# Second attention layer: low f16 halves of the negative-branch values Vn moved from the vector engine to GpSimd, interleaved with the gather of sparse tiles

A Trainium2 kernel in raw Bass, reviewed for correctness before it was run.

## The reference

~~~python
import numpy as np
import jax
import jax.numpy as jnp
def _softmax(x, axis=-1):
    return jax.nn.softmax(x, axis=axis)
def _gelu(x):
    return jax.nn.gelu(x, approximate=True)
def _silu(x):
    return jax.nn.silu(x)
def _sigmoid(x):
    return jax.nn.sigmoid(x)
def _layernorm(x, axis=-1, eps=1e-5):
    m = jnp.mean(x, axis=axis, keepdims=True)
    v = jnp.var(x, axis=axis, keepdims=True)
    return (x - m) / jnp.sqrt(v + eps)
def _scatter_add(tgt, idx, src, axis=0):
    return tgt.at[idx].add(src)
def _segment_sum(src, seg, n):
    return jax.ops.segment_sum(src, seg, n)
kernel_name = 'mk_adj_preln_d2_adj_256_02dfce'
def setup_inputs(seed: int = 0):
    np.random.seed(seed)
    _w = jnp.asarray
    def _rec_inputs():
        import jax
        import jax.numpy as jnp
        _gk = jax.random.key(seed)
        x = -0.000929 + 1 * jax.random.normal(jax.random.fold_in(_gk, 1), (8192, 256), jnp.float32)
        _a = jax.random.bernoulli(jax.random.fold_in(_gk, 2), 0.000488281, (8192, 8192))
        _a = jnp.logical_or(_a, jnp.swapaxes(_a, -1, -2))
        _a = jnp.logical_or(_a, jnp.eye(8192, dtype=bool))
        adj = _a.astype(jnp.int32)
        return x, adj
    x, adj = _rec_inputs()
    def _L0_gnn_setup():
        import jax, jax.numpy as jnp
        import numpy as np
        NEG_INF = -1000000000.0
        LEAKY_SLOPE = 0.2
        key = jax.random.key(seed)
        k1, k2, k3, k4 = jax.random.split(key, 4)
        N, F_IN, F_OUT = (4096, 256, 256)
        h = jax.random.normal(k1, (N, F_IN), dtype=jnp.float32)
        adj = jax.random.randint(k2, (N, N), 0, 2, dtype=jnp.int32)
        W = jax.random.normal(k3, (F_IN, F_OUT), dtype=jnp.float32) / np.sqrt(F_IN)
        a = jax.random.normal(k4, (2 * F_OUT,), dtype=jnp.float32) / np.sqrt(2 * F_OUT)
        return {'h': h, 'adj': adj, 'W': W, 'a': a}
    _L0_gnn_all = _L0_gnn_setup()
    _L0_gnn_in = {k: v for k, v in _L0_gnn_all.items() if k in ('W', 'a', )}
    del _L0_gnn_all
    def _L1_gnn_setup():
        import jax, jax.numpy as jnp
        import numpy as np
        N, D = (8192, 256)
        NEG_BIG = -9000000000000000.0
        key = jax.random.key(seed)
        k1, k2, k3 = jax.random.split(key, 3)
        h = jax.random.normal(k1, (N, D), dtype=jnp.float32)
        adj = jax.random.randint(k2, (N, N), 0, 2, dtype=jnp.int32)
        bound = np.sqrt(6.0 / (2 * D + 1)).astype(np.float32)
        a = jax.random.uniform(k3, (2 * D, 1), dtype=jnp.float32, minval=-bound, maxval=bound)
        return {'h': h, 'adj': adj, 'a': a}
    _L1_gnn_all = _L1_gnn_setup()
    _L1_gnn_in = {k: v for k, v in _L1_gnn_all.items() if k in ('a', )}
    del _L1_gnn_all
    return {
        "x": x,
        "adj": adj,
        "L0_gnn_W": _L0_gnn_in["W"],
        "L0_gnn_a": _L0_gnn_in["a"],
        "L1_gnn_a": _L1_gnn_in["a"],
    }
def reference(x, adj, L0_gnn_W, L0_gnn_a, L1_gnn_a):
    import jax
    import jax.numpy as jnp
    def _L0_gnn_ref(h, adj, W, a):
        import jax, jax.numpy as jnp
        import numpy as np
        NEG_INF = -1000000000.0
        LEAKY_SLOPE = 0.2
        Wh = h @ W
        F_OUT = Wh.shape[1]
        e_left = Wh @ a[:F_OUT]
        e_right = Wh @ a[F_OUT:]
        e = e_left[:, None] + e_right[None, :]
        e = jnp.where(adj == 0, jnp.float32(NEG_INF), e)
        attention = jax.nn.softmax(e, axis=1)
        h_prime = attention @ Wh
        return jax.nn.leaky_relu(h_prime, negative_slope=LEAKY_SLOPE)
    def _L1_gnn_ref(h, adj, a):
        import jax, jax.numpy as jnp
        import numpy as np
        N, D = (8192, 256)
        NEG_BIG = -9000000000000000.0
        d = h.shape[1]
        h1 = h @ a[:d]
        h2 = h @ a[d:]
        e = jax.nn.leaky_relu(h1 + h2.T, negative_slope=0.01)
        attention = jnp.where(adj > 0, e, NEG_BIG)
        attention = jax.nn.softmax(attention, axis=1)
        return attention @ h
    h = jnp.maximum(_layernorm(x, axis=-1), 0.0)
    x = x + _L0_gnn_ref(h, adj, L0_gnn_W, L0_gnn_a)
    h = jnp.maximum(_layernorm(x, axis=-1), 0.0)
    x = x + _L1_gnn_ref(h, adj, L1_gnn_a)
    return x
_drawn_inputs = setup_inputs
def setup_inputs(seed=0):
    import zlib
    import numpy as np
    out = dict(_drawn_inputs(seed))
    spreads = {}
    factors = {}
    for name, (base, spread) in spreads.items():
        noise = np.random.default_rng([zlib.crc32(name.encode()), seed]).standard_normal(out[name].shape)
        drawn = base * np.exp(spread * noise) if base else spread * noise
        out[name] = jnp.asarray(drawn.astype(out[name].dtype))
    for name, factor in factors.items():
        out[name] = (out[name] * factor).astype(out[name].dtype)
    return out
~~~

## The kernel before

This version passed the check below.

Parts that the change does not touch are left out, as marked.

~~~python
import concourse.bass as bass
from concourse import mybir
from contextlib import ExitStack
def two_layer_graph_attention(nc, x, adj, w0, a0, a1, pack_w, key_w, key_pos, ident, out):
    f32, f16 = mybir.dt.float32, mybir.dt.float16
    bf16, u16, i32 = mybir.dt.bfloat16, mybir.dt.uint16, mybir.dt.int32
    ALU = mybir.AluOpType
    ACT = mybir.ActivationFunctionType
    AX = mybir.AxisListType
    RMAX = bass.bass_isa.ReduceOp.max
    P = 128
    N, D = x.shape
    T = N // P
    EPS = 1e-5
    SLOPE0 = 0.2
    SLOPE1 = 0.01
    VS = 2048.0
    BITS = 16
    WPB = P // BITS
    ROW = D + 2
    DV = D + 1
    Q = 4
    QC = N // Q
    QB = QC // P
    XC = 8
    XB = 4
    LAG = 6
    UN = 8
    NPK = 4
    PKL = 3
    NX = 4
    SP0 = T // 2
    NS = T - SP0
    KW = 8
    KPB = P // KW
    NK = N // KW
    SLOTS = 24
    ROUNDS = 3
    pk_d = nc.dram_tensor("packed_adj", (T, P, T * WPB), u16).ap()
    x1_d = nc.dram_tensor("x_after_layer0", (T, P, D), f32).ap()
    h_d = nc.dram_tensor("h_of_layer1", (T, P, ROW), f32).ap()
    h1_d = nc.dram_tensor("h1_row", (T, P), f32).ap()
# ... lines 43 to 46 left out
    with outer:
        def psum(name):
            return outer.enter_context(nc.psum_tensor(name, [P, 512], f32))
        bank = [psum(f"bank{i}") for i in range(8)]
        h1all = outer.enter_context(nc.sbuf_tensor("h1all", [P, T], f32))
        h2all = outer.enter_context(nc.sbuf_tensor("h2all", [P, T], f32))
        cand = outer.enter_context(nc.sbuf_tensor("cand", [P, NS + 1, SLOTS], f32))
        cnt = outer.enter_context(nc.sbuf_tensor("cnt", [P, NS], f32))
        full = outer.enter_context(nc.sbuf_tensor("full", [P, 4], f32))
        idf = outer.enter_context(nc.sbuf_tensor("idf", [P, P], f32))
        ctx = ExitStack()
        with ctx:
            def sb(name, shape, dt):
                return ctx.enter_context(nc.sbuf_tensor(name, shape, dt))
            def sem(name):
                return ctx.enter_context(nc.semaphore(name))
            H = sb("H", [P, T, ROW], f32)
# ... lines 64 to 243 left out
            @block.gpsimd
            def _(pool):
                nc.gpsimd.memset(hh[:, :, D:ROW], 1.0).then_inc(ones_set, 1)
                nc.gpsimd.memset(H[:, :, D:ROW], 1.0).then_inc(ones_set, 1)
                nc.gpsimd.memset(eps[:, :], EPS).then_inc(ones_set, 1)
                pool.wait_ge(rmax_ready, 1)
                nc.gpsimd.partition_all_reduce(Mb[:, :], rmax[:, :], P, RMAX).then_inc(M_ready, 1)
                with pool.Fori(0, NS) as m:
                    pool.wait_ge(ksg_ready, m * 4 + 4)
                    nc.gpsimd.tensor_tensor(ksg[:, :], ksg[:, :], keypos[:, :], ALU.mult)\
                        .then_inc(kmul_ready, 1)
                    pool.wait_ge(kmul_ready, m + 1)
                    nc.gpsimd.tensor_tensor(kraw, kraw, ksg[:, :], ALU.add).then_inc(keys_ready, 1)
            @block.scalar
            def _(act):
# ... lines 259 to 350 left out
            def _(dve):
# ... lines 352 to 372 left out
                for c in range(T // XC):
# ... lines 374 to 386 left out
                    nc.vector.scalar_tensor_tensor(nmr[:, cs], mv[:, cs, 0], -1.0, rstd[:, cs],
                                                   ALU.mult, ALU.mult).then_inc(nmr_ready, 1)
                    if c:
                        dots(c - 1)
# ... lines 391 to 412 left out
                dve.wait_ge(M_ready, 1)
                nc.vector.tensor_scalar(nM[:, :], Mb[:, :], -1.0, None, ALU.mult).then_inc(nM_ready, 1)
                dve.wait_ge(p0_ready, 1)
                nc.vector.tensor_scalar(p0s[:, :], p0[:, :], VS, None, ALU.mult).then_inc(p0s_ready, 1)
                with dve.Fori(0, T // 4) as k:
                    for j in range(4):
# ... lines 419 to 422 left out
                        nc.vector.tensor_tensor(V0[:, t, 1, :], vtmp[:, j, :], V0[:, t, 0, :],
                                                ALU.subtract).then_inc(v0_ready, 1)
                def normalise(t, b):
                    dve.wait_ge(acc_ready, t + 1)
                    nc.vector.reciprocal(rden[:, :], acc[b][:, D:DV]).then_inc(rden_ready, 1)
                    dve.wait_ge(rden_ready, t + 1)
                    nc.vector.tensor_scalar(agg[:, :], acc[b][:, 0:D], rden[:, :], None, ALU.mult)\
                        .then_inc(agg_ready, 1)
                def keep_dots(t, b):
                    nc.vector.tensor_copy(h1all[:, bass.ds(t, 1)], h12[:, 0:1]).then_inc(h12_kept, 1)
                    nc.vector.tensor_copy(h2all[:, bass.ds(t, 1)], h12[:, 1:2]).then_inc(h12_kept, 1)
                    nc.vector.tensor_copy(hh[:, b, DV:ROW], h12[:, 1:2]).then_inc(h12_kept, 1)
                def finish(t, b, n_in, reuse, kept):
                    dve.wait_ge(ysb_ready, t + 1)
# ... lines 437 to 454 left out
                    nc.vector.scalar_tensor_tensor(nmr1[:, :], mv1[:, 0:1], -1.0, rstd1[:, :],
                                                   ALU.mult, ALU.mult).then_inc(nmr1_ready, 1)
                    dve.wait_ge(hh_ready, t + 1)
                    if kept is not None:
# ... lines 459 to 481 left out
                def decode(e):
                    n = [0]
                    PER = 6 + 5 * ROUNDS - 1 + 6
# ... lines 485 to 572 left out
            @block.tensor
            def _(pe):
                pe.wait_ge(const_in, 16 * 7)
                pe.wait_ge(ulhs_ready, 2)
                for c in range(2):
                    last = nc.tensor.matmul(ups[:, c * P:(c + 1) * P], ulhs[:, c, :], idf[:, :],
                                            start=True, stop=True)
                last.then_inc(ups_ready, 1)
                def pack(t, b, first):
                    if not first:
                        pe.wait_ge(pk_ready, t - 1)
                    for q in range(Q):
                        pe.wait_ge(conv_done, t * Q + q + 1)
                        for jb in range(q * QB, (q + 1) * QB):
                            last = nc.tensor.matmul(pkps[b][:, jb * WPB:(jb + 1) * WPB],
# ... lines 588 to 590 left out
                def keys(t, b):
                    pe.wait_ge(adjT_ready, t + 1)
                    if t is not SP0:
                        pe.wait_ge(ksg_ready, (t - SP0) * 4)
                    for jb in range(T):
                        at = jb * KPB % (NK // 2)
# ... lines 597 to 600 left out
                def transpose_agg(t):
                    pe.wait_ge(agg_ready, t + 1)
                    for c in range(2):
                        last = nc.tensor.transpose(tps[:, c * P:(c + 1) * P],
                                                   agg[:, c * P:(c + 1) * P], idf[:, :])
                    last.then_inc(tr_ready, 1)
                def project(t):
                    pe.wait_ge(aggT_ready, t + 1)
                    for c in range(2):
                        last = nc.tensor.matmul(yps[:, 0:D], aggT[:, c, :], w_sb[:, c, :],
                                                start=(c == 0), stop=(c == 1))
                    last.then_inc(y_ready, 1)
                def aggregate(t, b, v0_wait=False, reuse=True, tail=True):
                    pe.wait_ge(adjT_ready, t + 1)
                    if reuse:
                        pe.wait_ge(agg_ready, t - 1)
                    for jb in range(T):
                        if v0_wait:
                            pe.wait_ge(v0_ready, jb + 1)
                        for s in range(2):
                            last = nc.tensor.matmul(acc[b][:, 0:DV], adjT_h[:, b, jb, :],
# ... lines 622 to 637 left out
                for b in range(2):
                    pack(SP0 + b + 1, (b + 1) % 2, False)
                    keys(SP0 + b, b)
                    aggregate(SP0 + b, b)
                with pe.Fori(SP0 // 2 + 1, T // 2 - 1) as k:
                    for b in range(2):
                        pack(k * 2 + b + 1, (b + 1) % 2, False)
# ... lines 645 to 653 left out
        G = 4
        NG = T // G
        NGD = SP0 // G
        GC = G * P
        CB = 4
        NC = T // CB
        HS = 4
        GB = 8
        NB = SLOTS // GB
        GT = NS // NGD
        BIG = 2.0 ** 100
        SURE = 12
        STEP = 3
        CT = NC // GT
        assert CT == NB + 1
        LATE = 2
        ctx = ExitStack()
        with ctx:
            def sb(name, shape, dt):
                return ctx.enter_context(nc.sbuf_tensor(name, shape, dt))
            def sem(name):
                return ctx.enter_context(nc.semaphore(name))
            Vp = sb("Vp", [P, T, 2, ROW], f16)
            Vn = sb("Vn", [P, T, 2, ROW], f16)
            adjp = sb("adjp", [P, 2, CB, GC], u16)
            adjp_h = adjp[:, :, :, :].bitcast(f16)
            adjn = sb("adjn", [P, 2, CB, GC], u16)
            adjn_h = adjn[:, :, :, :].bitcast(f16)
            adjn_b = adjn[:, :, :, :].bitcast(bf16)
            pkg = sb("pkg", [P, 2, G, T * WPB], u16)
            h1bc = sb("h1bc", [P, 2, GC], f32)
            hs = sb("hs", [P, HS, ROW], f32)
            x1g = sb("x1g", [P, G, D], f32)
            evp = sb("evp", [P, G, DV], f32)
            evn = hs[:, :, 0:DV]
            gat = sb("gat", [P, NB, GB, ROW], f32)
            sacc = sb("sacc", [P, 2, DV], f32)
            x1s = sb("x1s", [P, 2, D], f32)
            ix = sb("ix", [P, 2, SLOTS], i32)
            e8 = sb("e8", [P, 2, 2, GB], f32)
            m8 = sb("m8", [P, GB], f32)
            w8 = sb("w8", [P, GB], f32)
            hb = sb("hb", [P, 2, T + 1], f32)
            hbt = sb("hbt", [P, 2, 2], f32)
            srd = sb("srd", [P, 1], f32)
            h1T = sb("h1T", [T, P], f32)
            M1 = sb("M1", [P, 4], f32)
            red_in = sb("red_in", [P, NS + 2], f32)
            red = sb("red", [P, NS + 2], f32)
            redi = sb("redi", [P, NS + 2], i32)
            pdum = sb("pdum", [P, 2], f32)
            E = sb("E", [P, 2, T], f32)
            Es = sb("Es", [P, 2, T], f32)
            nh2 = sb("nh2", [P, T], f32)
            sM = sb("sM", [P, 2, T], f32)
# ... lines 709 to 714 left out
            fac = sb("fac", [P, 2, G], f32)
            h_in = [sem(f"h_in{i}") for i in range(HS)]
            pkg_in = [sem(f"pkg_in{i}") for i in range(2)]
            h1bc_in = [sem(f"h1bc_in{i}") for i in range(2)]
            x1g_in = sem("x1g_in")
            h1T_ps = sem("h1T_ps")
            h1T_sb = sem("h1T_sb")
            h1_out = sem("h1_out")
            mx_ready = sem("mx_ready")
            M_all = sem("M_all")
            redi_ready = sem("redi_ready")
            gat_zero = sem("gat_zero")
            nh2_ready = sem("nh2_ready")
            negM_ready = sem("negM_ready")
            E_ready = sem("E_ready")
            Es_ready = sem("Es_ready")
            sM_ready = sem("sM_ready")
            s01_ready = sem("s01_ready")
            tM_ready = sem("tM_ready")
            dM_ready = sem("dM_ready")
            ab_ready = sem("ab_ready")
            vhi1_ready = sem("vhi1_ready")
            v_ready = sem("v_ready")
            sign_ready = sem("sign_ready")
            bits_ready = sem("bits_ready")
            pos_ready = sem("pos_ready")
            neg_ready = sem("neg_ready")
            chunk_used = sem("chunk_used")
            evp_ready = sem("evp_ready")
            evn_ready = sem("evn_ready")
            den2_ready = sem("den2_ready")
            den_ready = sem("den_ready")
            rd_ready = sem("rd_ready")
            fac_ready = sem("fac_ready")
            on_ready = sem("on_ready")
            op_ready = sem("op_ready")
            o_ready = sem("o_ready")
            o_out = sem("o_out")
            ix_ready = sem("ix_ready")
            gathered = sem("gathered")
            pdum_done = sem("pdum_done")
            gat_in = [sem(f"gat_in{i}") for i in range(NB)]
            e8_ready = sem("e8_ready")
            m8_ready = sem("m8_ready")
# ... lines 759 to 768 left out
            def _(sp):
                def load_words(g, b):
                    sp.dma_start(pkg[:, b, :, :], pk_d[bass.ds(g * G, G), :, :]
                                 .rearrange("g p n -> p g n")).then_inc(pkg_in[b], 16)
                def load_h1(g, b):
                    sp.dma_start(h1bc[:, b, :], h1_d[bass.ds(g * G, G), :]
                                 .rearrange("g p -> (g p)").rearrange("(o n) -> o n", o=1)
                                 .partition_broadcast(P)).then_inc(h1bc_in[b], 16)
                for b in range(HS):
                    sp.dma_start(hs[:, b, :], h_d[b]).then_inc(h_in[b], 16)
                load_words(0, 0)
                load_words(1, 1)
                sp.wait_ge(h1T_sb, 1)
                sp.dma_start(h1_d, h1T[:, :]).then_inc(h1_out, 16)
                sp.wait_ge(h1_out, 16)
                load_h1(0, 0)
                load_h1(1, 1)
                with sp.Fori(1, T // HS) as k:
                    for b in range(HS):
                        sp.wait_ge(v_ready, (k - 1) * (2 * HS) + 2 * b + 2)
                        sp.dma_start(hs[:, b, :], h_d[bass.ds(k * HS + b, 1), :, :]
                                     .rearrange("o p n -> p (o n)")).then_inc(h_in[b], 16)
                def group(g, b, ahead, first):
                    if not first:
                        sp.wait_ge(o_out, g * 16)
                    sp.dma_start(x1g[:, :, :], x1_d[bass.ds(g * G, G), :, :]
                                 .rearrange("g p n -> p g n")).then_inc(x1g_in, 16)
                    if ahead:
                        sp.wait_ge(bits_ready, g * NC + NC)
                        load_words(g + 2, b)
                        sp.wait_ge(sign_ready, g * NC + NC)
                        load_h1(g + 2, b)
                    sp.wait_ge(o_ready, g * G + G)
                    sp.dma_start(out_v[:, bass.ds(g * G, G), :], x1g[:, :, :]).then_inc(o_out, 16)
                group(0, 0, True, True)
                group(1, 1, True, False)
                with sp.Fori(1, NGD // 2 - 1) as k:
                    for b in range(2):
                        group(k * 2 + b, b, True, False)
# ... lines 808 to 810 left out
                for b in range(2):
                    sp.wait_ge(so_out[b], NS // 2 * 16)
                with sp.If(sp.value_load(redi[0:1, NS + 1:NS + 2]) > 0):
                    load_words(NGD, 0)
                    load_words(NGD + 1, 1)
                    load_h1(NGD, 0)
                    load_h1(NGD + 1, 1)
                    with sp.Fori(NGD // 2, NG // 2 - 1) as k:
                        for b in range(2):
                            group(k * 2 + b, b, True, False)
                    group(NG - 2, 0, False, False)
                    group(NG - 1, 1, False, False)
                    sp.wait_ge(o_out, NG * 16)
            @block.gpsimd
            def _(pool):
                nc.gpsimd.memset(gat[:, :, :, :], 0.0).then_inc(gat_zero, 1)
                nc.gpsimd.memset(pdum[:, :], 0.0).then_inc(gat_zero, 1)
                pool.wait_ge(mx_ready, 1)
                nc.gpsimd.partition_all_reduce(red[:, :], red_in[:, :], P, RMAX).then_inc(M_all, 1)
                pool.wait_ge(redi_ready, 1)
                pool.wait_ge(gat_zero, 2)
                h_rows = h_d.rearrange("t p n -> (t p) n")
                fetched = [pool.alloc_register(f"fetched{r}") for r in range(NB)]
                for r in range(NB):
                    pool.reg_mov(fetched[r], 0)
                def batch_complete(r):
                    pool.wait_ge(gat_in[r], pool.snap(fetched[r]))
                    pool.sem_inc(gathered, 1)
                def gather_tile(m, b, first):
                    count = pool.value_load(redi[0:1, bass.ds(m, 1)])
                    for i in range(NB):
                        pool.wait_ge(ix_ready, m + 1)
                        if not first:
                            pool.wait_ge(row_added, (m - 1) * SLOTS + (i + 1) * GB)
                        if not first or i:
                            pool.wait_ge(pdum_done, m * NB + i)
                        nc.gpsimd.tensor_tensor(pdum[:, 0:1], pdum[:, 1:2], pdum[:, 1:2], ALU.mult)\
                            .then_inc(pdum_done, 1)
                        def fetch(slots):
                            for s in slots:
                                pool.indirect_dma_start(
                                    gat[:, i, s - i * GB, :], None, h_rows,
                                    bass.IndirectOffsetOnAxis(ap=ix[:, b, s:s + 1], axis=0))\
                                    .then_inc(gat_in[i], 16)
                            pool.reg_add(fetched[i], fetched[i], 16 * len(slots))
                        def fetch_if(s0, s1):
                            with pool.If(count > s0):
                                fetch(range(s0, s1))
                        s = i * GB
                        end = s + GB
                        told = first and i == 0
                        while s < end:
                            if s < SURE:
                                e = min(end, SURE, s + STEP)
                                fetch(range(s, e))
                            else:
                                e = min(end, s + STEP - (s - SURE) % STEP)
                                fetch_if(s, e)
                            s = e
                            if not told:
                                batch_complete((i - 1) % NB)
                                told = True
                gather_tile(0, 0, True)
                gather_tile(1, 1, False)
                with pool.Fori(1, NS // 2) as k:
                    for b in range(2):
                        gather_tile(k * 2 + b, b, False)
                batch_complete(NB - 1)
            @block.scalar
            def _(act):
                for b in range(2):
                    act.dma_start(x1s[:, b, :], x1_d[SP0 + b]).then_inc(x1s_in[b], 16)
                act.wait_ge(negM_ready, 2)
                nc.scalar.activation(E[:, 0, :], h2all[:, :], ACT.Exp, bias=M1[:, 2:3])\
                    .then_inc(E_ready, 1)
                nc.scalar.activation(E[:, 1, :], h2all[:, :], ACT.Exp, scale=SLOPE1, bias=M1[:, 3:4])\
                    .then_inc(E_ready, 1)
                act.wait_ge(dM_ready, 2)
                nc.scalar.activation(ab[:, :, :], dM[:, :, :], ACT.Exp).then_inc(ab_ready, 1)
                act.wait_ge(Es_ready, 1)
                def high_halves(t, j, n_in):
                    act.wait_ge(h_in[j], n_in)
                    for s, V in ((0, Vp), (1, Vn)):
                        nc.scalar.activation(V[:, t, 0, :], hs[:, j, :], ACT.Copy,
                                             scale=Es[:, s, t:t + 1]).then_inc(vhi1_ready, 1)
                def signs(n, b, g2, c, reuse):
                    if reuse:
                        act.wait_ge(chunk_used, n - 1)
                    for jb in range(CB):
                        j = c * CB + jb
                        i = nc.scalar.activation(adjn_b[:, b, jb, :], h1bc[:, g2, :], ACT.Relu,
                                                 scale=-BIG, bias=nh2[:, j:j + 1])
                    i.then_inc(sign_ready, 1)
                def sums(g, first):
# ... lines 905 to 907 left out
                    for i in range(G):
                        nc.scalar.activation(evn[:, i, :], bank[2 * i + 1][:, 0:DV], ACT.Copy)\
                            .then_inc(evn_ready, 1)
                def scale_sums(g):
# ... lines 912 to 916 left out
                def weights(q, i):
                    act.wait_ge(gathered, q + 1)
                    if q is not 0 and q is not 1:
                        act.wait_ge(m8_ready, q - 1)
                    for k, scale in ((0, 1.0), (1, SLOPE1)):
                        nc.scalar.activation(e8[:, i % 2, k, :], gat[:, i % NB, :, DV], ACT.Exp, scale=scale,
                                             bias=hbt[:, i // NB % 2, k:k + 1]).then_inc(e8_ready, 1)
                def tile_out(m, b, fill=True):
                    act.wait_ge(so_ready, m + 1)
# ... lines 926 to 963 left out
                with act.If(act.value_load(redi[0:1, NS + 1:NS + 2]) > 0):
# ... lines 965 to 972 left out
                    dense(NGD + 1, 1, NGD * 8 + 16, True)
                    with act.Fori(NGD // 2 + 1, NG // 2) as k:
                        for b in range(2):
                            dense(k * 2 + b, b, k * 16 + 16, True)
                    scale_sums(NG - 1)
            @block.vector
            def _(dve):
                nc.vector.tensor_copy(red_in[:, 0:NS], cnt[:, :])
                nc.vector.reduce_max(red_in[:, NS:NS + 1], h2all[:, :], AX.X)
                nc.vector.reduce_max(red_in[:, NS + 1:NS + 2], full[:, :], AX.X).then_inc(mx_ready, 1)
                dve.wait_ge(h1T_ps, 1)
                nc.vector.tensor_copy(h1T[:, :], bank[7][0:T, 0:P]).then_inc(h1T_sb, 1)
                nc.vector.tensor_scalar(nh2[:, :], h2all[:, :], -BIG, None, ALU.mult)\
                    .then_inc(nh2_ready, 1)
                def indices(m, b):
                    nc.vector.tensor_copy(hbt[:, b, :], hb[:, :, bass.ds(m + SP0, 1)]
                                          .rearrange("p k o -> p (k o)"))
                    nc.vector.tensor_scalar(ix[:, b, :], cand[:, bass.ds(m, 1), :]
                                            .rearrange("p o s -> p (o s)"), -1.0, 0.0, ALU.add,
                                            ALU.max).then_inc(ix_ready, 1)
                nc.vector.memset(cand[:, NS:NS + 1, :], 0.0)
                nc.vector.memset(hb[:, :, T:T + 1], 0.0)
                dve.wait_ge(M_all, 1)
                nc.vector.tensor_copy(redi[:, 0:NS], red[:, 0:NS])
                nc.vector.tensor_scalar(redi[:, NS + 1:NS + 2], red[:, NS + 1:NS + 2], 0.0, None,
                                        ALU.is_gt).then_inc(redi_ready, 1)
                Mh = red[:, NS:NS + 1]
                nc.vector.tensor_scalar(M1[:, 2:3], Mh, -1.0, None, ALU.mult).then_inc(negM_ready, 1)
                nc.vector.tensor_scalar(M1[:, 3:4], Mh, -SLOPE1, None, ALU.mult)\
                    .then_inc(negM_ready, 1)
                dve.wait_ge(negM_ready, 2)
                nc.vector.tensor_scalar(sM[:, 0, :], h1all[:, :], Mh, None, ALU.add)\
                    .then_inc(sM_ready, 1)
                dve.wait_ge(sM_ready, 1)
                nc.vector.tensor_scalar(sM[:, 1, :], sM[:, 0, :], SLOPE1, None, ALU.mult)\
                    .then_inc(s01_ready, 1)
                dve.wait_ge(s01_ready, 1)
                nc.vector.tensor_tensor(tM[:, :], sM[:, 0, :], sM[:, 1, :], ALU.max).then_inc(tM_ready, 1)
                dve.wait_ge(tM_ready, 1)
                for s in range(2):
                    nc.vector.tensor_tensor(dM[:, s, :], sM[:, s, :], tM[:, :], ALU.subtract)\
                        .then_inc(dM_ready, 1)
                dve.wait_ge(dM_ready, 2)
                for s in range(2):
                    nc.vector.tensor_scalar(hb[:, s, 0:T], dM[:, s, :], M1[:, 2 + s:3 + s], None, ALU.add)\
                        .then_inc(hb_ready, 1)
                dve.wait_ge(hb_ready, 2)
                indices(0, 0)
                dve.wait_ge(E_ready, 2)
                nc.vector.tensor_scalar(Es[:, :, :], E[:, :, :], VS, None, ALU.mult).then_inc(Es_ready, 1)
                dve.wait_ge(Es_ready, 1)
                def low_halves(t, j):
                    for s, V in ((0, Vp), (1, Vn)):
                        dve.wait_ge(vhi1_ready, 2 * t + s + 1)
                        nc.vector.scalar_tensor_tensor(V[:, t, 1, :], hs[:, j, :],
                                                       Es[:, s, t:t + 1], V[:, t, 0, :],
                                                       ALU.mult, ALU.subtract).then_inc(v_ready, 1)
                def split_chunk(n, b, g2, c, reuse, between=()):
                    if reuse:
                        dve.wait_ge(chunk_used, n - 1)
                    words = pkg[:, g2, :, :].rearrange("p g (t w) -> p t g w", w=WPB)
                    for k in range(BITS):
                        dst = adjp[:, b, :, :].rearrange("p t (g i) -> p t g i", g=G)\
                            [:, :, :, k * WPB:(k + 1) * WPB]
                        src = words[:, c * CB:(c + 1) * CB, :, :]
                        if k <= 14:
                            i = nc.vector.tensor_scalar(dst, src, 1 << k, 14 - k, ALU.bitwise_and,
                                                        ALU.logical_shift_left)
                        else:
                            i = nc.vector.tensor_scalar(dst, src, 1 << k, k - 14, ALU.bitwise_and,
                                                        ALU.logical_shift_right)
                    i.then_inc(bits_ready, 1)
                    both = adjp[:, b, :, :].rearrange("p t i -> p (t i)")
                    part = adjn[:, b, :, :].rearrange("p t i -> p (t i)")
                    for step in between[:1]:
# ... lines 1048 to 1055 left out
                def finish(g):
                    dve.wait_ge(chunk_used, g * NC + NC)
                    for i in range(G):
                        nc.vector.tensor_copy(evp[:, i, :], bank[2 * i][:, 0:DV]).then_inc(evp_ready, 1)
                    dve.wait_ge(evp_ready, g * G + G)
                    dve.wait_ge(evn_ready, g * G + G)
                    for s, ev in ((0, evp), (1, evn)):
                        nc.vector.tensor_tensor(den2[:, s, :], ab[:, s, bass.ds(g * G, G)],
                                                ev[:, :, D], ALU.mult).then_inc(den2_ready, 1)
                    dve.wait_ge(den2_ready, g * 2 + 2)
                    nc.vector.tensor_tensor(den[:, :], den2[:, 0, :], den2[:, 1, :], ALU.add)\
# ... lines 1067 to 1070 left out
                    for s in range(2):
                        nc.vector.tensor_tensor(fac[:, s, :], ab[:, s, bass.ds(g * G, G)], rd[:, :],
                                                ALU.mult).then_inc(fac_ready, 1)
                def finish_rows(g):
                    dve.wait_ge(fac_ready, g * 2 + 2)
                    for i in range(G):
                        dve.wait_ge(on_ready, g * G + i + 1)
                        nc.vector.scalar_tensor_tensor(evp[:, i, 0:D], evp[:, i, 0:D],
                                                       fac[:, 0, i:i + 1], evn[:, i, 0:D],
                                                       ALU.mult, ALU.add).then_inc(op_ready, 1)
                    dve.wait_ge(x1g_in, g * 16 + 16)
                    for i in range(G):
# ... lines 1083 to 1098 left out
                def add_row(q, i, s):
# ... lines 1100 to 1104 left out
                    else:
                        nc.vector.tensor_scalar(acc, row, w, None, ALU.mult).then_inc(row_added, 1)
                def tile_finish(m, b, n_in):
                    dve.wait_ge(row_added, m * SLOTS + SLOTS)
                    nc.vector.tensor_tensor(sacc[:, 0, :], sacc[:, 0, :], sacc[:, 1, :], ALU.add)\
                        .then_inc(sacc_ready, 1)
                    dve.wait_ge(sacc_ready, m + 1)
                    nc.vector.reciprocal(srd[:, :], sacc[:, 0, D:DV]).then_inc(srd_ready, 1)
                    dve.wait_ge(srd_ready, m + 1)
                    dve.wait_ge(x1s_in[b], n_in)
# ... lines 1115 to 1117 left out
                def group(g, g2, n_in, first=False):
                    dve.wait_ge(pkg_in[g2], n_in)
                    for c in range(NC):
# ... lines 1121 to 1126 left out
                        if first:
                            for j in range(CB):
                                low_halves(c * CB + j, j % HS)
                        if c == 0 and not first:
                            finish(g - 1)
                        if c == CT and not first:
                            finish_rows(g - 1)
                        if c % CT:
                            m = g * GT + c // CT
                            if c % CT == 1:
                                indices(m + 1, (c // CT + 1) % 2)
                            batch_add(g * (GT * NB) + k, k, m)
                        elif c or not first:
                            m = g * GT + c // CT - 1
                            b = (c // CT - 1) % 2
                            tile_finish(m, b, (m - b) * 8 + 16)
                dve.wait_ge(ab_ready, 1)
                group(0, 0, 16, first=True)
                group(1, 1, 16)
                with dve.Fori(1, NGD // 2) as k:
                    for g2 in range(2):
                        group(k * 2 + g2, g2, k * 16 + 16)
                for s in range(GB - LATE, GB):
                    add_row(NS * NB - 1, NB - 1, s)
                tile_finish(NS - 1, 1, NS // 2 * 16)
                finish(NGD - 1)
                finish_rows(NGD - 1)
                with dve.If(dve.value_load(redi[0:1, NS + 1:NS + 2]) > 0):
                    def dense(g, g2, n_in, tail):
                        dve.wait_ge(pkg_in[g2], n_in)
# ... lines 1157 to 1162 left out
                    dense(NGD, 0, NGD * 8 + 16, False)
                    dense(NGD + 1, 1, NGD * 8 + 16, True)
                    with dve.Fori(NGD // 2 + 1, NG // 2) as k:
                        for g2 in range(2):
                            dense(k * 2 + g2, g2, k * 16 + 16, True)
                    finish(NG - 1)
                    finish_rows(NG - 1)
            @block.tensor
            def _(pe):
                nc.tensor.transpose(bank[7][0:T, 0:P], h1all[:, :], idf[:, :]).then_inc(h1T_ps, 1)
                def group(g, first):
                    for c in range(NC):
                        n = g * NC + c
                        b = c % 2
                        pe.wait_ge(pos_ready, n + 1)
                        for jb in range(CB):
                            j = c * CB + jb
                            if first:
                                pe.wait_ge(v_ready, 2 * j + 2)
                            for i in range(G):
                                for part, (m, V) in enumerate(((adjp_h, Vp), (adjn_h, Vn))):
                                    if j == 0:
                                        if first and i == 0 and part == 0:
                                            pe.wait_ge(h1T_sb, 1)
                                        if not first:
                                            pe.wait_ge(evn_ready if part else evp_ready,
                                                       g * G - G + i + 1)
                                    for s in range(2):
                                        last = nc.tensor.matmul(
                                            bank[2 * i + part][:, 0:DV],
                                            m[:, b, jb, i * P:(i + 1) * P], V[:, j, s, 0:DV],
                                            start=(j == 0 and s == 0), stop=(j == T - 1 and s == 1))
                        last.then_inc(chunk_used, 1)
                group(0, True)
                with pe.Fori(1, NGD) as g:
                    group(g, False)
                pe.wait_ge(redi_ready, 1)
                with pe.If(pe.value_load(redi[0:1, NS + 1:NS + 2]) > 0):
                    with pe.Fori(NGD, NG) as g:
                        group(g, False)
_INS = ['x', 'adj', 'L0_gnn_W', 'L0_gnn_a', 'L1_gnn_a']
def kernel(**inputs):
    import numpy as np
    import concourse.bacc as bacc
    from concourse import mybir as _mybir
    from concourse.bass_utils import run_bass_kernel_spmd as run
    nc = bacc.Bacc("TRN2", target_bir_lowering=False, num_devices=1)
    arrays, args = {}, []
    def add(name, a):
        arrays[name] = a
        args.append(nc.dram_tensor(name, a.shape, _mybir.dt.from_np(a.dtype), kind="ExternalInput").ap())
# ... lines 1214 to 1224 left out
    out = nc.dram_tensor("out", inputs["x"].shape, _mybir.dt.float32, kind="ExternalOutput").ap()
# ... lines 1226 to 1229 left out
~~~

## The change

The vector engine carries most of the first group of the second layer, so half of its value-splitting work is handed to GpSimd. For each source tile GpSimd multiplies h by the negative-branch factor into a two-slot f32 scratch that borrows `evp`, then subtracts the f16 high half to get the low half of `Vn`. This work is interleaved, one chunk of four tiles at a time, with the batches that GpSimd gathers for the first four sparse tiles. The old `v_ready` counter is split into `vp_ready` and `vn_ready`, so the loader of `hs` and the tensor engine wait for both producers.

~~~diff
--- before.py
+++ after.py
@@ -684,8 +684,9 @@
             h1bc = sb("h1bc", [P, 2, GC], f32)
             hs = sb("hs", [P, HS, ROW], f32)
             x1g = sb("x1g", [P, G, D], f32)
             evp = sb("evp", [P, G, DV], f32)
+            vn = evp
             evn = hs[:, :, 0:DV]
             gat = sb("gat", [P, NB, GB, ROW], f32)
             sacc = sb("sacc", [P, 2, DV], f32)
             x1s = sb("x1s", [P, 2, D], f32)
@@ -733,9 +734,11 @@
             tM_ready = sem("tM_ready")
             dM_ready = sem("dM_ready")
             ab_ready = sem("ab_ready")
             vhi1_ready = sem("vhi1_ready")
-            v_ready = sem("v_ready")
+            vp_ready = sem("vp_ready")
+            vn_ready = sem("vn_ready")
+            vn_product = sem("vn_product")
             sign_ready = sem("sign_ready")
             bits_ready = sem("bits_ready")
             pos_ready = sem("pos_ready")
             neg_ready = sem("neg_ready")
@@ -784,9 +787,10 @@
                 load_h1(0, 0)
                 load_h1(1, 1)
                 with sp.Fori(1, T // HS) as k:
                     for b in range(HS):
-                        sp.wait_ge(v_ready, (k - 1) * (2 * HS) + 2 * b + 2)
+                        sp.wait_ge(vp_ready, (k - 1) * HS + b + 1)
+                        sp.wait_ge(vn_ready, (k - 1) * HS + b + 1)
                         sp.dma_start(hs[:, b, :], h_d[bass.ds(k * HS + b, 1), :, :]
                                      .rearrange("o p n -> p (o n)")).then_inc(h_in[b], 16)
                 def group(g, b, ahead, first):
                     if not first:
@@ -835,11 +839,21 @@
                     pool.reg_mov(fetched[r], 0)
                 def batch_complete(r):
                     pool.wait_ge(gat_in[r], pool.snap(fetched[r]))
                     pool.sem_inc(gathered, 1)
-                def gather_tile(m, b, first):
+                def low_halves(c):
+                    for t in range(c * CB, c * CB + CB):
+                        pool.wait_ge(vhi1_ready, 2 * t + 2)
+                        nc.gpsimd.tensor_scalar(vn[:, t % 2, :], hs[:, t % HS, 0:DV], Es[:, 1, t:t + 1],
+                                                None, ALU.mult).then_inc(vn_product, 1)
+                        pool.wait_ge(vn_product, t + 1)
+                        nc.gpsimd.tensor_tensor(Vn[:, t, 1, 0:DV], vn[:, t % 2, :], Vn[:, t, 0, 0:DV],
+                                                ALU.subtract).then_inc(vn_ready, 1)
+                def gather_tile(m, b, first, chunk=None):
                     count = pool.value_load(redi[0:1, bass.ds(m, 1)])
                     for i in range(NB):
+                        if chunk is not None:
+                            low_halves(chunk + i)
                         pool.wait_ge(ix_ready, m + 1)
                         if not first:
                             pool.wait_ge(row_added, (m - 1) * SLOTS + (i + 1) * GB)
                         if not first or i:
@@ -869,11 +883,12 @@
                             s = e
                             if not told:
                                 batch_complete((i - 1) % NB)
                                 told = True
-                gather_tile(0, 0, True)
-                gather_tile(1, 1, False)
-                with pool.Fori(1, NS // 2) as k:
+                for m in range(GT):
+                    gather_tile(m, m % 2, m == 0, m * CT)
+                    low_halves(m * CT + NB)
+                with pool.Fori(GT // 2, NS // 2) as k:
                     for b in range(2):
                         gather_tile(k * 2 + b, b, False)
                 batch_complete(NB - 1)
             @block.scalar
@@ -1021,13 +1036,12 @@
                 dve.wait_ge(E_ready, 2)
                 nc.vector.tensor_scalar(Es[:, :, :], E[:, :, :], VS, None, ALU.mult).then_inc(Es_ready, 1)
                 dve.wait_ge(Es_ready, 1)
                 def low_halves(t, j):
-                    for s, V in ((0, Vp), (1, Vn)):
-                        dve.wait_ge(vhi1_ready, 2 * t + s + 1)
-                        nc.vector.scalar_tensor_tensor(V[:, t, 1, :], hs[:, j, :],
-                                                       Es[:, s, t:t + 1], V[:, t, 0, :],
-                                                       ALU.mult, ALU.subtract).then_inc(v_ready, 1)
+                    dve.wait_ge(vhi1_ready, 2 * t + 1)
+                    nc.vector.scalar_tensor_tensor(Vp[:, t, 1, :], hs[:, j, :], Es[:, 0, t:t + 1],
+                                                   Vp[:, t, 0, :], ALU.mult, ALU.subtract)\
+                        .then_inc(vp_ready, 1)
                 def split_chunk(n, b, g2, c, reuse, between=()):
                     if reuse:
                         dve.wait_ge(chunk_used, n - 1)
                     words = pkg[:, g2, :, :].rearrange("p g (t w) -> p t g w", w=WPB)
@@ -1177,9 +1191,10 @@
                         pe.wait_ge(pos_ready, n + 1)
                         for jb in range(CB):
                             j = c * CB + jb
                             if first:
-                                pe.wait_ge(v_ready, 2 * j + 2)
+                                pe.wait_ge(vp_ready, j + 1)
+                                pe.wait_ge(vn_ready, j + 1)
                             for i in range(G):
                                 for part, (m, V) in enumerate(((adjp_h, Vp), (adjn_h, Vn))):
                                     if j == 0:
                                         if first and i == 0 and part == 0:
~~~

## The check

The check is the build for the chip, then a run in the instruction-level simulator with its race detector on. The run must end, and the outputs must be finite and agree with the reference within bounds. The ways it can end:

A. it passes
B. a data race: two accesses to the same memory (SBUF, PSUM or DRAM) that nothing orders, a PSUM bank conflict among them
C. a semaphore race: a wait that different increments can meet, or an increment or clear that is not ordered with a wait and can change what the wait sees
D. deadlock or hang: instructions wait on each other for ever, whether the build finds the cycle, the simulator stops, or the run times out
E. NaN or inf turns up in an output or on the way
F. wrong values: finite, but they differ from the reference by more than the check allows
G. a read of memory that was never written or still holds another tile's data, or an access out of bounds
H. the build refuses the kernel: no space, an operand or instruction that the hardware rules do not allow, or a check of the builder such as low-precision accumulation
I. the chip stops the program with an error

## The review, before the run

Constants: T=64, CB=HS=4, NC=16, NB=3, CT=4, GT=4, GB=8, SLOTS=24.

**Counts.** Pool runs `low_halves(m * CT + i)` for i=0..2 and then `low_halves(m * CT + NB)`. For m=0..3 that is chunks 0..15 in order, so `vn_ready` and `vn_product` both end at 64. DVE brings `vp_ready` to 64. SP waits for `(k - 1) * HS + b + 1`, which is t+1 for the tile leaving the `hs` slot. PE waits for `j + 1` on both. The counts are right. The loop change is also right: tiles 0..3 are unrolled, then `Fori(GT // 2, NS // 2)` covers 4..31.

**`hs` and `Es`.** ACT waits for `h_in` and `Es_ready` before `vhi1_ready`. Pool waits for `2 * t + 2`, so both reads are ordered. The refill waits for `vn_ready`, and that subtraction follows `vn_product`. Safe.

**`vn = evp`.** Slot t%2 is rewritten at t+2. Before that, Pool has waited for product t+1, which was issued after subtraction t, so the reuse is ordered if Pool completes in order. DVE first writes `evp` in `finish(0)`, after `chunk_used` reaches 16. PE only gets there after `vn_ready` 64. Safe.

**`Vn`.** Only columns 0:DV of the low half are written, and PE reads only `0:DV`. ACT writes the high half before `vhi1_ready` 2t+2. Safe.

**Numerics, space.** The product is f32 and is then subtracted and rounded to f16, as before. There are no new tensors and a net two more semaphores. GpSimd touches no PSUM.

**Progress.** This deserves the least trust. Pool's stream now carries waits on ACT, while ACT waits on Pool through `act.wait_ge(gathered, q + 1)`. Every batch but the very last is reported complete only inside the next batch, after its first fetch: `batch_complete((i - 1) % NB)`.

- Batch 0 of tile 0 is reported after `low_halves(1)`. DVE consumes it in chunk 1, and ACT has done chunk 1's high halves by then if it does them ahead of that chunk's weights.
- Batch 1 is reported after `low_halves(2)` and consumed in chunk 2. This is also fine.
- Batch 2 (q=2) is consumed by `batch_add` in chunk 3. Its report sits in `gather_tile(1, 1, False, 4)`, i=0. Before it, Pool runs `low_halves(3)` and then `low_halves(4)`.

`low_halves(4)` starts with t=16 and waits for `vhi1_ready` ≥ 34. ACT supplies that in `high_halves(16, ...)`, which is chunk 4 work.

If ACT walks chunks as DVE does (high halves, signs, then weights), it stands in chunk 3 at `weights(2, 2)` waiting for `gathered` ≥ 3. `gathered` is 2 and `vhi1_ready` is 32. Pool cannot report batch 2 before ACT reaches chunk 4, and ACT cannot reach chunk 4 before the report.

DVE then waits in `batch_add` for batch 2's weights, PE waits for chunk 4's `pos_ready`, and SP waits for `vp_ready` 17. No other engine can raise either counter. In the old version Pool's gather never waited on `vhi1_ready`, so this cycle did not exist.

The ACT chunk loop is left out of the listing. The cycle disappears only if ACT issues chunk c+1's high halves before chunk c's weights. That seems unlikely: those halves need `hs` refilled after DVE's chunk c low halves, so the placement would delay the weights DVE needs next. DVE's visible order is low halves, then `batch_add` within one chunk, which suggests ACT mirrors it.

The other Pool waits close. `row_added` 8 for tile 1 batch 0 needs only DVE's early chunks. `ix_ready` 2 comes in chunk 1.

A: 25%, B: 5%, C: 1%, D: 63%, E: 1%, F: 1%, G: 1%, H: 3%, I: 0%
Forecast: D

## The result

The version deadlocked.

~~~text
DeadlockException: Deadlock detected!
simulate(): machine quiescent with 15 timeline(s) still parked — deadlock:
  core 0 I-11531: parked on SemWait { wait: SyncWait { sync_type: semaphore, id: 224, ant_name: Some("e8_ready"), wait_mode: sem_ge_imm, wait_value: Some(6), wait_reg: None }, receive_overhead_ns: 7 }
  core 0 I-11533: parked on DeviceAcquire { device: Engine { engine: DVE, component: WAIT_STAGE }, role: OTHER, parts: DeviceParts { mask: 65535, mode: 0 } }
  core 0 I-11535: parked on DeviceAcquire { device: Engine { engine: DVE, component: WAIT_STAGE }, role: OTHER, parts: DeviceParts { mask: 65535, mode: 0 } }
  core 0 I-17086: parked on SemWait { wait: SyncWait { sync_type: semaphore, id: 205, ant_name: Some("pos_ready"), wait_mode: sem_ge_imm, wait_value: Some(5), wait_reg: None }, receive_overhead_ns: 12 }
  core 0 I-8147: parked on SemWait { wait: SyncWait { sync_type: semaphore, id: 200, ant_name: Some("vp_ready"), wait_mode: sem_ge_reg, wait_value: None, wait_reg: Some("SP_tmp_8144") }, receive_overhead_ns: 0 }
  core 0 I-8582: parked on SemWait { wait: SyncWait { sync_type: semaphore, id: 199, ant_name: Some("vhi1_ready"), wait_mode: sem_ge_imm, wait_value: Some(34), wait_reg: None }, receive_overhead_ns: 35 }
  core 0 I-8584: parked on DeviceAcquire { device: Engine { engine: Pool, component: WAIT_STAGE }, role: OTHER, parts: DeviceParts { mask: 65535, mode: 0 } }
  core 0 I-8586: parked on DeviceAcquire { device: Engine { engine: Pool, component: WAIT_STAGE }, role: OTHER, parts: DeviceParts { mask: 65535, mode: 0 } }
  core 0 I-8588: parked on DeviceAcquire { device: Engine { engine: Pool, component: WAIT_STAGE }, role: OTHER, parts: DeviceParts { mask: 65535, mode: 0 } }
  core 0 I-8590: parked on DeviceAcquire { device: Engine { engine: Pool, component: WAIT_STAGE }, role: OTHER, parts: DeviceParts { mask: 65535, mode: 0 } }
  core 0 I-8592: parked on DeviceAcquire { device: Engine { engine: Pool, component: WAIT_STAGE }, role: OTHER, parts: DeviceParts { mask: 65535, mode: 0 } }
  core 0 I-8594: parked on DeviceAcquire { device: Engine { engine: Pool, component: WAIT_STAGE }, role: OTHER, parts: DeviceParts { mask: 65535, mode: 0 } }
  core 0 I-8596: parked on DeviceAcquire { device: Engine { engine: Pool, component: WAIT_STAGE }, role: OTHER, parts: DeviceParts { mask: 65535, mode: 0 } }
  core 0 I-8599: parked on DeviceAcquire { device: Engine { engine: Pool, component: WAIT_STAGE }, role: OTHER, parts: DeviceParts { mask: 65535, mode: 0 } }
[cut]
~~~

## The repair

A later version passed the same check. Against the failing version:

~~~diff
--- before.py
+++ after.py
@@ -845,20 +845,18 @@
                         pool.wait_ge(vhi1_ready, 2 * t + 2)
                         nc.gpsimd.tensor_scalar(vn[:, t % 2, :], hs[:, t % HS, 0:DV], Es[:, 1, t:t + 1],
                                                 None, ALU.mult).then_inc(vn_product, 1)
                         pool.wait_ge(vn_product, t + 1)
                         nc.gpsimd.tensor_tensor(Vn[:, t, 1, 0:DV], vn[:, t % 2, :], Vn[:, t, 0, 0:DV],
                                                 ALU.subtract).then_inc(vn_ready, 1)
                 def gather_tile(m, b, first, chunk=None):
                     count = pool.value_load(redi[0:1, bass.ds(m, 1)])
                     for i in range(NB):
-                        if chunk is not None:
-                            low_halves(chunk + i)
                         pool.wait_ge(ix_ready, m + 1)
                         if not first:
                             pool.wait_ge(row_added, (m - 1) * SLOTS + (i + 1) * GB)
                         if not first or i:
                             pool.wait_ge(pdum_done, m * NB + i)
                         nc.gpsimd.tensor_tensor(pdum[:, 0:1], pdum[:, 1:2], pdum[:, 1:2], ALU.mult)\
                             .then_inc(pdum_done, 1)
                         def fetch(slots):
                             for s in slots:
@@ -878,21 +876,25 @@
                                 e = min(end, SURE, s + STEP)
                                 fetch(range(s, e))
                             else:
                                 e = min(end, s + STEP - (s - SURE) % STEP)
                                 fetch_if(s, e)
                             s = e
                             if not told:
                                 batch_complete((i - 1) % NB)
                                 told = True
+                        if chunk is not None:
+                            if i == 0 and chunk:
+                                low_halves(chunk)
+                            low_halves(chunk + i + 1)
+                low_halves(0)
                 for m in range(GT):
                     gather_tile(m, m % 2, m == 0, m * CT)
-                    low_halves(m * CT + NB)
                 with pool.Fori(GT // 2, NS // 2) as k:
                     for b in range(2):
                         gather_tile(k * 2 + b, b, False)
                 batch_complete(NB - 1)
             @block.scalar
             def _(act):
                 for b in range(2):
                     act.dma_start(x1s[:, b, :], x1_d[SP0 + b]).then_inc(x1s_in[b], 16)
                 act.wait_ge(negM_ready, 2)
~~~

## Which parts matter

Each of these was run through the same check:

- only the part of the repair at lines 854 to 855 (from `if chunk is not None:`) of the failing version: deadlocked, as before
- only the part of the repair at lines 887 to 889 (from `for m in range(GT):`) of the failing version: failed with a data race ("RaceCondition: Single-core race (core 0) / READ(hs) without proper synchronization with prior op WRITE(hs) that updates h_in0 to 32, but this READ only waited on h_in0 >= 16. The prior op is SDMA packets on HWDGE queue of SP (qSPDynamicHW) engines 0,1,2,3,4,5,6,7,8,9,10,11,12,13,14,15 (#536 on engine 0). / Prior Instruction I-8154 :  SP DMACopy out=[dt.float32@hs_set:[[1032, 128], [1, 258]], R64[SP_bcreg0_lo:SP_bcreg0_hi]] in=[dt.float32@h_of_layer1_set:R[SP_tmp_8152][[258, 128], [1, 258]], R64[SP_bcreg0_lo:SP_bcreg0_hi]] queue=qSPDynamicHW mode=Copy oob")

## Why

**The fault.** The Pool program puts `low_halves(chunk + i)` at the head of each batch of the first four tiles. Every fetched batch but the very last is reported inside the next batch, by `batch_complete((i - 1) % NB)`. At a tile boundary the report of the old tile's last batch therefore sits behind a wait that belongs to the next chunk.

**Pool in code order:**
- Tile 0, i=0: `low_halves(0)`, fetch batch 0, no report (`told = first and i == 0`).
- i=1: `low_halves(1)`, first fetch, report batch 0.
- i=2: `low_halves(2)`, first fetch, report batch 1. `gathered` is now 2.
- After the tile: `low_halves(m * CT + NB)`, which is chunk 3.
- Tile 1, i=0: `low_halves(4)`, then the first fetch, then the report of batch 2.

`low_halves(4)` begins at t=16 and waits for `vhi1_ready` ≥ 2·16+2 = 34. That is the value printed for I-8582. The Pool entries after it wait for the engine's wait stage.

**ACT.** `weights` waits for `gathered` ≥ q+1 and raises `e8_ready` twice per batch. DVE is parked on `e8_ready` ≥ 6, so it lacks the weights of q=2. These need `gathered` ≥ 3, and Pool has given 2.

The ACT chunk loop is left out, and the one parked entry that was cut would fit ACT. The counts still place ACT. Pool has finished chunks 0 to 3, so `vn_ready` is 16. In each chunk DVE runs its low halves before `batch_add`, so at batch 2 in chunk 3 `vp_ready` is 16. SP has then refilled tiles 16 to 19. Its parked `vp_ready` wait comes out as 17, which is k=5, b=0; the register value is not printed. So `hs` is not what keeps ACT from tile 16. ACT must reach `weights` for batch 2 before the high halves of tile 16.

**The cycle.** Pool, before reporting batch 2, waits for ACT's high halves of tile 16. ACT, before those high halves, waits for the report of batch 2. DVE waits for ACT's weights. SP waits for DVE's next `vp_ready`. PE waits for `pos_ready` 5, the wait of chunk 4.

By the same order, tiles 1 to 2 and 2 to 3 would meet it again, at `low_halves(8)` and `low_halves(12)`.

**The repair.** It runs `low_halves(0)` first, then places the other calls after the fetch and the report. In tile 1, i=0, batch 2 is reported before `low_halves(4)` and `low_halves(5)`. Each chunk still runs once and in order: 0; 1, 2, 3; 4, 5, 6, 7; and so on to 15. No wait on chunk 4 now stands ahead of batch 2's report, so this cures the cycle and does not merely quiet the check.

**The parts.** Neither part that was run alone is enough.
- Deleting only lines 854 to 855 leaves chunks 3, 7, 11 and 15. By count, Pool's first call then waits for `vhi1_ready` ≥ 26, while SP holds tile 4 on `vn_ready` ≥ 1. That is a different stall from the original one.
- Lines 887 to 889 alone add `low_halves(0)` while the calls at the batch heads stay, so chunk 0 runs twice. The first pass raises `vn_ready` to 4, so SP may load tile 4 into slot 0. The second pass still reads slot 0 as tile 0, ordered only by `h_in0` ≥ 16. This fits the reported race against the write that takes `h_in0` to 32.

The added block after `told = True` puts the low halves behind the report. It cannot cure the cycle while the calls at lines 854 to 855 still stand ahead of that report.

A smaller repair would be to move only the i=0 call, for a nonzero `chunk`, behind `batch_complete` (not run). The split of `v_ready` and the borrowing of `evp` by `vn` are unchanged in the passing version and have nothing to do with the deadlock.

## On a chip

A chip would hang too: the cycle lies in the order of semaphore waits in the Pool and ACT programs and needs no simulator rule. The Trainium skill's page "Debugging Trainium Hangs" lists an unsatisfiable set of semaphore waits among the usual causes of a kernel hang. No run on a chip is shown.

## The review in hindsight

The review was right and named the mechanism. The deciding step was placing the report of batch 2 in Pool's code order: "Its report sits in `gather_tile(1, 1, False, 4)`, i=0. Before it, Pool runs `low_halves(3)` and then `low_halves(4)`." It worked out `vhi1_ready` ≥ 34 for Pool and chunk 4's `pos_ready` for PE, and both match the tool text. Its `vp_ready` 17 for SP agrees with the counts, although the message does not print that value.

It also tested the boundaries that do work, batches 0 and 1, before blaming the tile boundary. It stated the one condition it could not read, the order of ACT's chunk loop, as a condition. The parked values, with SP's refills counted, confirm that condition. No real flaw affected the forecast.

## What to carry to other kernels

When work with new waits is inserted into an engine's stream, list every signal that stands later in that stream and ask whether the engine it now waits for needs one of them first. Deferred reports are the risky ones: a batch announced inside the next batch inherits every wait placed at that batch's head. Trace the boundary trips separately, because here batches 0 and 1 passed and only the step from one tile to the next closed the cycle. When such calls are moved, count that each chunk still runs exactly once: each part of this repair alone broke that count, and the runs ended in another deadlock and a data race.
